# A change to a kernel

A Trainium2 kernel in raw Bass. Each change is traced through the code before it is run; then its result is given, and at the end why.

## The inputs

From the reference program:

~~~python
kernel_name = 'mk_xattn_ffn_d2_seqx_r4_b799e8'
~~~

The reference program's inputs, by name, type and shape:

~~~text
x: float32 [8, 256, 256]
ctx_1024: float32 [8, 256, 256]
mask_BxSxS2_bk1: bool [8, 256, 256]
L0_xattn_Wq: float32 [256, 256]
L0_xattn_bq: float32 [256]
L0_xattn_Wk: float32 [256, 256]
L0_xattn_bk: float32 [256]
L0_xattn_Wv: float32 [256, 256]
L0_xattn_bv: float32 [256]
L0_xattn_Wo: float32 [256, 256]
L0_xattn_bo: float32 [256]
L0_ffn_w_gate: float32 [704, 256]
L0_ffn_w_up: float32 [704, 256]
L0_ffn_w_down: float32 [256, 704]
L1_xattn_W_Q: float32 [256, 1024]
L1_xattn_W_K: float32 [256, 1024]
L1_xattn_W_V: float32 [256, 1024]
L1_xattn_W_O: float32 [1024, 256]
L1_ffn_w1: float32 [256, 1024]
L1_ffn_b1: float32 [1024]
L1_ffn_w2: float32 [1024, 256]
L1_ffn_b2: float32 [256]
~~~

## The kernel

This version passes the check below.

~~~python
from contextlib import ExitStack
import concourse.bass as bass
from concourse import mybir
F32 = mybir.dt.float32
U8 = mybir.dt.uint8
I32 = mybir.dt.int32
ALU = mybir.AluOpType
ACT = mybir.ActivationFunctionType
AX_X = mybir.AxisListType.X
P = 128
BATCH, SEQ, DM = 8, 256, 256
GROUP = 512
TILES = GROUP // P
GROUPS = BATCH * SEQ // GROUP
KC = DM // P
HEADS = 16
DK0, DK1 = 16, 64
PAD0 = 32
QUADS = HEADS * PAD0 // P
PAIRS = HEADS * DK1 // P
UNITS = HEADS * (GROUP // SEQ)
FF0, FF1 = 704, 1024
FC0 = -(-FF0 // P)
FC1 = FF1 // P
BLOCK = 16
LN_EPS = 1e-5
CLIP = 1e-12
MASKED = -1.0e30
FIX = 1.5 * 2.0 ** 15
STEP = 0.25
KNOT = 1.5 * 2.0 ** 21
DOWN = STEP / 2 - 2.0 ** -9
EXPONENT = 0x7F800000
GRID = 1.5 * 2.0 ** 22
TIES_DOWN = 1.0 + 2.0 ** -21
PRING, TRING = 5, 3
LEAD = 3
GELUS = 6
AHEAD, BEHIND = 4, 2
HALF_FF = FF0 // 2
PIECE = 384
class Jobs:
    def __init__(self):
        self.turns = [0] * 8
        self.place = {}
    def add(self, key, bank):
        self.place[key] = (bank, self.turns[bank])
        self.turns[bank] += 1
class Pass:
    def __init__(self, jobs, ahead, again, turn):
        self.jobs, self.ahead, self.again, self.turn = jobs, ahead, again, turn
    def count(self, key, done):
        bank, n = self.jobs.place[key]
        return self.turn * self.again[bank] + (self.ahead[bank] + n + done)
def jobs_layer0(with_last_layer):
    jobs = Jobs()
    for m in range(QUADS):
        jobs.add(("k0", m), 4 + m)
    for t in range(TILES):
        jobs.add(("v0", t), t)
    if with_last_layer:
        jobs_last_hidden(jobs)
    for c in range(KC):
        jobs.add(("xT0", c), 6 + c)
    for m in range(QUADS):
        jobs.add(("q0", m), m)
    if with_last_layer:
        jobs_last_out(jobs)
    for i in range(UNITS):
        jobs.add(("s0", i), i % 4)
        jobs.add(("t0", i), 4 + i % 2)
    for q in range(QUADS):
        jobs.add(("pv0", q), 6 + q % 2)
    for q in range(QUADS):
        jobs.add(("sum0", q), q)
    for t in range(TILES):
        jobs.add(("o0", t), 4 + t)
    return jobs
def jobs_last_hidden(jobs):
    for c in range(KC):
        jobs.add(("xT3", c), 4 + c)
    for m in range(FC1):
        jobs.add(("f", m), m % 4)
def jobs_last_out(jobs):
    for t in range(TILES):
        jobs.add(("o2", t), 4 + t)
def jobs_weights(weight_jobs):
    jobs = Jobs()
    for n in range(len(weight_jobs)):
        jobs.add(("w", n), n % 8)
    return jobs
def jobs_middle():
    jobs = Jobs()
    for m in range(PAIRS):
        jobs.add(("k1", m), m)
    for c in range(KC):
        jobs.add(("xT1", c), 4 + c)
    for t in range(TILES):
        for n in range(4):
            jobs.add(("gu", t, n), n)
        for n in range(2):
            jobs.add(("hT", t, n), 4 + n)
        jobs.add(("d", t), 6 + t % 2)
    for t in range(TILES):
        for n in range(2):
            jobs.add(("v1", t, n), 2 * t + n)
    for c in range(KC):
        jobs.add(("xT2", c), c)
    for m in range(PAIRS):
        jobs.add(("q1", m), (m + 2) % 8)
    for i in range(UNITS):
        jobs.add(("s1", i), i % 4)
        jobs.add(("t1", i), 4 + i % 2)
    for p in range(PAIRS):
        jobs.add(("pv1", p), 6 + p % 2)
    for t in range(TILES):
        jobs.add(("o1", t), t)
    return jobs
def jobs_last_layer():
    jobs = Jobs()
    jobs_last_hidden(jobs)
    jobs_last_out(jobs)
    return jobs
def unit0(i):
    return i // 8, i // 4 % 2, i % 4
def unit1(i):
    return i // 4, i // 2 % 2, i % 2
def xattn_ffn_twice(nc, x, ctxT, mask, wq0, bq0, wk0, bk0, wv0, bv0, wo0, wgate, wup, wdown,
                    wq1, wk1, wv1, wo1, w1, b1, w2, b2, ident, spread, out):
    up_blocks = [(w, r, c) for w in range(2) for r in range(FC0) for c in range(KC)]
    down_blocks = [(2, r, c) for r in range(KC) for c in range(FC0)]
    weight_blocks = up_blocks + down_blocks
    weight_jobs = [weight_blocks[n:n + 4] for n in range(0, len(weight_blocks), 4)]
    opening, weights, middle, crossing, closing = (
        jobs_layer0(False), jobs_weights(weight_jobs), jobs_middle(), jobs_layer0(True), jobs_last_layer())
    nothing = [0] * 8
    before_loop = [a + b for a, b in zip(opening.turns, weights.turns)]
    before_last = [a + b for a, b in zip(before_loop, middle.turns)]
    in_turn = [a + b for a, b in zip(middle.turns, crossing.turns)]
    def opening_pass():
        return Pass(opening, nothing, nothing, 0)
    def weights_pass():
        return Pass(weights, opening.turns, nothing, 0)
    def middle_pass(g):
        return Pass(middle, before_loop, in_turn, g)
    def crossing_pass(g):
        return Pass(crossing, before_last, in_turn, g)
    def closing_pass():
        return Pass(closing, before_last, in_turn, GROUPS - 1)
    with ExitStack() as ctx:
        def sb(name, shape, dt=F32):
            return ctx.enter_context(nc.sbuf_tensor(name, shape, dt))
        def sem(name):
            return ctx.enter_context(nc.semaphore(name))
        bank = [ctx.enter_context(nc.psum_tensor(f"bank{b}", [P, 512], F32)) for b in range(8)]
        wq0_s, wk0_s = sb("wq0_s", [P, KC, QUADS * P]), sb("wk0_s", [P, KC, QUADS * P])
        wv0_s, wo0_s = sb("wv0_s", [P, KC, DM]), sb("wo0_s", [P, QUADS, DM])
        wgu_s = sb("wgu_s", [P, KC, 2, FF0])
        wd_s = sb("wd_s", [P, FC0, DM])
        wq1_s, wk1_s, wv1_s = (sb(n, [P, KC, HEADS * DK1]) for n in ("wq1_s", "wk1_s", "wv1_s"))
        wo1_s = sb("wo1_s", [P, PAIRS, DM])
        w1_s, w2_s = sb("w1_s", [P, KC, FF1]), sb("w2_s", [P, FC1, DM])
        bq0_s, bk0_s, b1_s = sb("bq0_s", [P, QUADS]), sb("bk0_s", [P, QUADS]), sb("b1_s", [P, FC1])
        bv0_s, b2_s = sb("bv0_s", [P, DM]), sb("b2_s", [P, DM])
        ident_s, spread_s = sb("ident_s", [P, P]), sb("spread_s", [P, P])
        holder = sb("holder", [P, 1 + UNITS])
        minus_half = sb("minus_half", [P, TILES])
        gelu_bias = sb("gelu_bias", [P, 3])
        x_s, ctxT_s = sb("x_s", [P, TILES, DM]), sb("ctxT_s", [P, KC, GROUP])
        mask_s, maskbias = sb("mask_s", [P, 4, SEQ // 4], I32), sb("maskbias", [P, 4, SEQ])
        res_a, res_b = sb("res_a", [P, TILES, DM]), sb("res_b", [P, TILES, DM])
        xn, xnT = sb("xn", [P, TILES, DM]), sb("xnT", [P, KC, GROUP])
        ffn_out = sb("ffn_out", [P, TILES, DM])
        stats, moments = sb("stats", [P, TILES, 6]), sb("moments", [P, TILES, 2])
        var_eps, rstd = sb("var_eps", [P, TILES]), sb("rstd", [P, TILES])
        v0 = sb("v0", [P, TILES, HEADS, PAD0])
        big_q, big_k, big_v, big_c = (sb(n, [P, 8, GROUP]) for n in ("big_q", "big_k", "big_v", "big_c"))
        ring = sb("ring", [P, PRING + TRING, 2 * SEQ])
        row_max, row_sum, row_inv = (sb(n, [P, UNITS, 2]) for n in ("row_max", "row_sum", "row_inv"))
        block_max, scale, inv_scale = (sb(n, [P, TILES * DM // BLOCK]) for n in ("block_max", "scale", "inv_scale"))
        xn0 = res_a
        k0, q0 = big_k[:, 0:QUADS, :], big_k[:, QUADS:2 * QUADS, :]
        c0raw, c0 = big_c[:, 0:QUADS, :], big_c[:, QUADS:2 * QUADS, :]
        q1, k1, c1 = big_q, big_k, big_c
        v1 = big_v[:, :, :].rearrange("p (t n) c -> p t (n c)", t=TILES)
        hT = big_c[:, 0:FC0, :]
        yT = big_q
        gelu_buf = [big[:, 4 * n:4 * n + 4, :] for big in (big_v, big_c, ring) for n in range(2)]
        probs = [ring[:, n, :].rearrange("p (a k) -> p a k", a=2) for n in range(PRING)]
        probsT = [ring[:, PRING + n, :].rearrange("p (a q) -> p a q", a=2) for n in range(TRING)]
        flat_ring = ring[:, :, :].rearrange("p n c -> p (n c)")
        fp4_temps = flat_ring[:, 0:1024], flat_ring[:, 1024:2048]
        hid = [flat_ring[:, 2048 + n * FC0 * P:2048 + (n + 1) * FC0 * P] for n in range(2)]
        gate_raw = big_q[:, :, :].rearrange("p a b -> p (a b)")[:, 0:FC0 * DM].rearrange("p (r k) -> p r k", k=DM)
        up_raw = big_q[:, :, :].rearrange("p a b -> p (a b)")[:, FC0 * DM:2 * FC0 * DM].rearrange("p (r k) -> p r k", k=DM)
        down_raw = big_v[:, 0:3, :].rearrange("p a b -> p (a b)").rearrange("p (r k) -> p r k", r=KC)
        weight_temps = big_v[:, 3, :], big_v[:, 4, :]
        small_loaded, fp4_loaded, l0_loaded, l1_loaded = sem("small_loaded"), sem("fp4_loaded"), sem("l0_loaded"), sem("l1_loaded")
        x_loaded, ctx_loaded, mask_loaded = sem("x_loaded"), sem("ctx_loaded"), sem("mask_loaded")
        stored, out_free = sem("stored"), sem("out_free")
        consts_set, fp4_cleared, wquant = sem("consts_set"), sem("fp4_cleared"), sem("wquant")
        filled = [sem(f"filled{b}") for b in range(8)]
        drained = [sem(f"drained{b}") for b in range(8)]
        ln_stats, ln_moments, ln_var, ln_rstd, xn_ready = (sem(n) for n in ("ln_stats", "ln_moments", "ln_var", "ln_rstd", "xn_ready"))
        quant = sem("quant")
        max0, inv0, clipped0 = sem("max0"), sem("inv0"), sem("clipped0")
        bias_ready, exp1, inv1, norm1_dve, norm1_pool = (sem(n) for n in ("bias_ready", "exp1", "inv1", "norm1_dve", "norm1_pool"))
        silu_ready, hid_ready = sem("silu_ready"), sem("hid_ready")
        g_knot, g_line, g_low, g_high, g_relu, g_diff, y_ready = (sem(n) for n in ("g_knot", "g_line", "g_low", "g_high", "g_relu", "g_diff", "y_ready"))
        o_bias, o_round, out_ready = sem("o_bias"), sem("o_round"), sem("out_ready")
        def is_filled(at, key):
            return filled[at.jobs.place[key][0]], at.count(key, 1)
        def is_drained(at, key):
            return drained[at.jobs.place[key][0]], at.count(key, 1)
        def psum(at, key):
            return bank[at.jobs.place[key][0]]
        def fill(at, key):
            return filled[at.jobs.place[key][0]]
        def drain(at, key):
            return drained[at.jobs.place[key][0]]
        x_d = x.rearrange("(g t p) d -> g p t d", p=P, t=TILES)
        out_d = out.rearrange("(g t p) d -> g t p d", p=P, t=TILES)
        ctxT_d = ctxT.rearrange("(c p) (g n) -> g p c n", p=P, n=GROUP)
        mask_d = mask.rearrange("(g b) (a p) k -> g p (b a) k", b=2, p=P)
        block = ctx.enter_context(nc.Block())
        @block.sync
        def _(sp):
            def load_group(g):
                sp.dma_start(x_s[:], x_d[bass.ds(g, 1)].rearrange("a p t d -> p (a t) d")).then_inc(x_loaded, 16)
            def load_ctx(g):
                src = ctxT_d[bass.ds(g, 1)].rearrange("a p c n -> p (a c) n")
                sp.dma_start(ctxT_s[:], src).then_inc(ctx_loaded, 16)
            def load_mask(g):
                src = mask_d[bass.ds(g, 1)].rearrange("a p m k -> p (a m) k")
                sp.dma_start(mask_s[:], src).then_inc(mask_loaded, 16)
            def store_group(g):
                for t in range(TILES):
                    sp.wait_ge(out_ready, g * TILES + t + 1)
                    dst = out_d[bass.ds(g, 1), t].rearrange("a p d -> p (a d)")
                    sp.dma_start(dst, res_b[:, t, :]).then_inc(stored, 16)
                sp.wait_ge(stored, g * (16 * TILES) + 16 * TILES)
                sp.sem_inc(out_free, 1)
            load_ctx(0)
            load_group(0)
            for w, raw in ((wgate, gate_raw), (wup, up_raw)):
                whole = FF0 // P
                sp.dma_start(raw[:, 0:whole, :], w[0:whole * P, :].rearrange("(r p) k -> p r k", p=P)).then_inc(fp4_loaded, 16)
                sp.dma_start(raw[0:FF0 - whole * P, whole, :], w[whole * P:FF0, :]).then_inc(fp4_loaded, 16)
            sp.dma_start(down_raw[:, :, 0:FF0], wdown.rearrange("(r p) k -> p r k", p=P)).then_inc(fp4_loaded, 16)
            sp.sem_inc(out_free, 1)
            load_mask(0)
            for dst, src in ((wk1_s, wk1), (wv1_s, wv1), (wq1_s, wq1), (wo1_s, wo1), (w1_s, w1), (w2_s, w2)):
                sp.dma_start(dst[:], src.rearrange("(c p) n -> p c n", p=P)).then_inc(l1_loaded, 16)
            with sp.Fori(0, GROUPS - 1) as g:
                sp.wait_ge(ln_var, g * 4 + 2)
                load_group(g + 1)
                sp.wait_ge(bias_ready, g + 1)
                load_mask(g + 1)
                sp.wait_ge(*is_filled(middle_pass(g), ("v1", TILES - 1, 1)))
                load_ctx(g + 1)
                store_group(g)
            store_group(GROUPS - 1)
        @block.gpsimd
        def _(pool):
            pool.memset(minus_half[:], -0.5).then_inc(consts_set, 1)
            pool.memset(gelu_bias[:, 0:1], -KNOT).then_inc(consts_set, 1)
            pool.memset(gelu_bias[:, 1:2], -(KNOT - STEP)).then_inc(consts_set, 1)
            pool.memset(gelu_bias[:, 2:3], -4.0).then_inc(consts_set, 1)
            pool.memset(v0[:], 0.0).then_inc(consts_set, 1)
            pool.wait_ge(consts_set, 5)
            pool.memset(v0[:, :, :, DK0:DK0 + 1].rearrange("p t h d -> p (t h) d"), 1.0).then_inc(consts_set, 1)
            pool.wait_ge(consts_set, 6)
            def ln_power(n):
                pool.wait_ge(ln_var, n + 1)
                pool.tensor_tensor(rstd[:], var_eps[:], minus_half[:], ALU.pow).then_inc(ln_rstd, 1)
            def mask_to_bias():
                pool.tensor_scalar(maskbias[:], mask_s[:].bitcast(U8), MASKED, None, ALU.mult).then_inc(bias_ready, 1)
            def normalize_second_heads(g):
                for i in range(UNITS):
                    if unit1(i)[2] == 1:
                        pool.wait_ge(inv1, g * UNITS + i + 1)
                        for a in range(2):
                            ins = pool.tensor_tensor(probs[i % PRING][:, a, :], probs[i % PRING][:, a, :],
                                                     row_inv[:, i, a:a + 1].to_broadcast([P, SEQ]), ALU.mult)
                        ins.then_inc(norm1_pool, 1)
            def gelu_difference(g, m, buf):
                pool.wait_ge(g_high, g * FC1 + m + 1)
                pool.tensor_tensor(buf[:, 2, :], buf[:, 3, :], buf[:, 2, :], ALU.subtract).then_inc(g_diff, 1)
            def gelu_finish(g, m, buf):
                pool.wait_ge(g_relu, g * FC1 + m + 1)
                pool.wait_ge(g_line, g * (3 * FC1) + 3 * m + 3)
                pool.tensor_tensor(yT[:, m, :], buf[:, 1, :], buf[:, 0, :], ALU.add).then_inc(y_ready, 1)
            def gelu(g):
                for m in range(FC1 + 1):
                    if m < FC1:
                        gelu_difference(g, m, gelu_buf[m % GELUS])
                    if m >= 1:
                        gelu_finish(g, m - 1, gelu_buf[(m - 1) % GELUS])
            ln_power(0)
            pool.wait_ge(mask_loaded, 16)
            mask_to_bias()
            with pool.Fori(0, GROUPS - 1) as g:
                ln_power(g * 4 + 1)
                ln_power(g * 4 + 2)
                normalize_second_heads(g)
                ln_power(g * 4 + 3)
                pool.wait_ge(mask_loaded, g * 16 + 32)
                ln_power(g * 4 + 4)
                mask_to_bias()
                gelu(g)
            last = GROUPS - 1
            ln_power(last * 4 + 1)
            ln_power(last * 4 + 2)
            normalize_second_heads(last)
            ln_power(last * 4 + 3)
            gelu(last)
        @block.scalar
        def _(act):
            for dst, src in ((ident_s, ident), (spread_s, spread), (bq0_s, bq0), (bk0_s, bk0), (b1_s, b1)):
                act.dma_start(dst[:], src).then_inc(small_loaded, 16)
            for dst, src in ((bv0_s, bv0), (b2_s, b2)):
                act.dma_start(dst[:], src.partition_broadcast(P)).then_inc(small_loaded, 16)
            for dst, src in ((wk0_s, wk0), (wv0_s, wv0), (wq0_s, wq0), (wo0_s, wo0)):
                act.dma_start(dst[:], src.rearrange("(c p) n -> p c n", p=P)).then_inc(l0_loaded, 16)
            def evacuate_weights(at):
                for n, blocks in enumerate(weight_jobs):
                    key = ("w", n)
                    act.wait_ge(*is_filled(at, key))
                    for j, (w, r, c) in enumerate(blocks):
                        src = psum(at, key)[:, j * P:(j + 1) * P]
                        if w == 2:
                            dst = wd_s[:, c, r * P:(r + 1) * P]
                        else:
                            cols = min(P, FF0 - r * P)
                            dst, src = wgu_s[:, c, w, r * P:r * P + cols], src[:, 0:cols]
                        ins = act.activation(dst, src, ACT.Copy)
                    ins.then_inc(drain(at, key), 1)
            def evacuate_xT(at, s, dst):
                for c in range(KC):
                    key = (f"xT{s}", c)
                    act.wait_ge(*is_filled(at, key))
                    act.activation(dst[:, c, :], psum(at, key)[:], ACT.Copy).then_inc(drain(at, key), 1)
            def evacuate_probsT(at, s, u):
                key = (f"t{s}", u)
                act.wait_ge(*is_filled(at, key))
                act.activation(probsT[u % TRING][:, :, :].rearrange("p a q -> p (a q)"), psum(at, key)[:], ACT.Copy).then_inc(drain(at, key), 1)
            def hidden(at, m, buf):
                act.wait_ge(*is_filled(at, ("f", m)))
                act.activation(buf[:, 0, :], psum(at, ("f", m))[:], ACT.Identity, bias=b1_s[:, m:m + 1]).then_inc(drain(at, ("f", m)), 1)
            def gelu_ends(g, m, buf):
                act.wait_ge(g_knot, g * (4 * FC1) + 4 * m + 4)
                act.activation(buf[:, 3, :], buf[:, 2, :], ACT.Gelu, bias=gelu_bias[:, 0:1]).then_inc(g_low, 1)
                act.wait_ge(g_low, g * FC1 + m + 1)
                act.activation(buf[:, 2, :], buf[:, 2, :], ACT.Gelu, bias=gelu_bias[:, 1:2]).then_inc(g_high, 1)
            def gelu_above(g, m, buf):
                act.activation(buf[:, 0, :], buf[:, 0, :], ACT.Relu, bias=gelu_bias[:, 2:3]).then_inc(g_relu, 1)
            def last_layer(at, g, with_layer0):
                evacuate_xT(at, 3, xnT)
                for m in range(FC1 + AHEAD):
                    if m < FC1:
                        if m >= GELUS:
                            act.wait_ge(y_ready, g * FC1 + m - GELUS + 1)
                        hidden(at, m, gelu_buf[m % GELUS])
                    if m == 6 and with_layer0:
                        evacuate_xT(at, 0, xnT)
                    if m >= AHEAD:
                        u = m - AHEAD
                        gelu_ends(g, u, gelu_buf[u % GELUS])
                        gelu_above(g, u, gelu_buf[u % GELUS])
            def layer0_keys(at):
                for m in range(QUADS):
                    act.wait_ge(*is_filled(at, ("k0", m)))
                    act.activation(k0[:, m, :], psum(at, ("k0", m))[:], ACT.Identity, bias=bk0_s[:, m:m + 1]).then_inc(drain(at, ("k0", m)), 1)
            def layer0_heads(at, units):
                for i in range(UNITS + LEAD + 1):
                    if 0 <= i - LEAD < UNITS:
                        evacuate_probsT(at, 0, i - LEAD)
                    if i < UNITS:
                        act.wait_ge(max0, units + i + 1)
                        for a in range(2):
                            ins = act.activation(probs[i % PRING][:, a, :], psum(at, ("s0", i))[:, a * SEQ:(a + 1) * SEQ], ACT.Exp,
                                                 bias=row_max[:, i, a:a + 1], accum_out=row_sum[:, i, a:a + 1])
                        ins.then_inc(drain(at, ("s0", i)), 1)
                    if i >= 8 + LEAD and (i - LEAD) % 8 == 0:
                        quad = (i - LEAD) // 8 - 1
                        key = ("pv0", quad)
                        act.wait_ge(*is_filled(at, key))
                        act.activation(c0raw[:, quad, :], psum(at, key)[:], ACT.Copy).then_inc(drain(at, key), 1)
            def fp4_and_layer1(at, g):
                for m in range(PAIRS):
                    act.wait_ge(*is_filled(at, ("k1", m)))
                    act.activation(k1[:, m, :], psum(at, ("k1", m))[:], ACT.Copy).then_inc(drain(at, ("k1", m)), 1)
                evacuate_xT(at, 1, xnT)
                for t in range(TILES + 1):
                    if t < TILES:
                        for n in range(2):
                            act.wait_ge(*is_filled(at, ("gu", t, n)))
                            if t >= 2 and n == 0:
                                act.wait_ge(*is_filled(at, ("hT", t - 2, 1)))
                            act.activation(hid[t % 2][:, n * HALF_FF:(n + 1) * HALF_FF], psum(at, ("gu", t, n))[:, 0:HALF_FF],
                                           ACT.Silu).then_inc(drain(at, ("gu", t, n)), 1)
                    if t >= 1:
                        for n in range(2):
                            key = ("hT", t - 1, n)
                            wide = (4, FC0 - 4)[n]
                            act.wait_ge(*is_filled(at, key))
                            act.activation(hT[:, 4 * n:4 * n + wide, (t - 1) * P:t * P],
                                           psum(at, key)[:, 0:wide * P].rearrange("p (c q) -> p c q", c=wide), ACT.Copy).then_inc(drain(at, key), 1)
                for t in range(TILES):
                    act.wait_ge(*is_filled(at, ("v1", t, 0)))
                    act.activation(v1[:, t, 0:512], psum(at, ("v1", t, 0))[:], ACT.Copy).then_inc(drain(at, ("v1", t, 0)), 1)
                evacuate_xT(at, 2, xnT)
                for m in range(PAIRS):
                    act.wait_ge(*is_filled(at, ("q1", m)))
                    act.activation(q1[:, m, :], psum(at, ("q1", m))[:], ACT.Copy, scale=float(DK1) ** -0.5).then_inc(drain(at, ("q1", m)), 1)
                for i in range(UNITS + LEAD + 1):
                    if 0 <= i - LEAD < UNITS:
                        evacuate_probsT(at, 1, i - LEAD)
                    if i < UNITS:
                        act.wait_ge(*is_drained(at, ("s1", i)))
                        for a in range(2):
                            ins = act.activation(probs[i % PRING][:, a, :], probs[i % PRING][:, a, :], ACT.Exp, scale=-1.0,
                                                 bias=row_max[:, i, a:a + 1], accum_out=row_sum[:, i, a:a + 1])
                        ins.then_inc(exp1, 1)
                    if i >= 4 + LEAD and (i - LEAD) % 4 == 0:
                        pair = (i - LEAD) // 4 - 1
                        key = ("pv1", pair)
                        act.wait_ge(*is_filled(at, key))
                        act.activation(c1[:, pair, :], psum(at, key)[:], ACT.Copy).then_inc(drain(at, key), 1)
            act.wait_ge(small_loaded, 16 * 7)
            layer0_keys(opening_pass())
            evacuate_xT(opening_pass(), 0, xnT)
            layer0_heads(opening_pass(), 0)
            evacuate_weights(weights_pass())
            with act.Fori(0, GROUPS - 1) as g:
                fp4_and_layer1(middle_pass(g), g)
                layer0_keys(crossing_pass(g))
                last_layer(crossing_pass(g), g, True)
                layer0_heads(crossing_pass(g), g * UNITS + UNITS)
            last = GROUPS - 1
            fp4_and_layer1(middle_pass(last), last)
            last_layer(closing_pass(), last, False)
        @block.vector
        def _(dve):
            def blocks_of(ap, nb):
                return ap.rearrange("p (b e) -> p b e", b=nb)
            def quantize(src, n, temps, signal, done):
                nb = n // BLOCK
                bm, sc, inv = block_max[:, 0:nb], scale[:, 0:nb], inv_scale[:, 0:nb]
                val, pw = temps[0][:, 0:n], temps[1][:, 0:n]
                wide = [P, nb, BLOCK]
                dve.tensor_reduce(bm, blocks_of(src, nb), AX_X, ALU.max, apply_absolute_value=True).then_inc(signal, 1)
                dve.wait_ge(signal, done + 1)
                dve.tensor_scalar(sc, bm, 1.0 / 6.0, 1e-12, ALU.mult, ALU.max).then_inc(signal, 1)
                dve.wait_ge(signal, done + 2)
                dve.tensor_scalar(inv, sc, TIES_DOWN, None, ALU.mult).then_inc(signal, 1)
                dve.wait_ge(signal, done + 3)
                dve.reciprocal(inv, inv).then_inc(signal, 1)
                dve.wait_ge(signal, done + 4)
                dve.tensor_tensor(blocks_of(val, nb), blocks_of(src, nb), inv.unsqueeze(2).to_broadcast(wide), ALU.mult).then_inc(signal, 1)
                dve.wait_ge(signal, done + 5)
                dve.tensor_scalar(pw.bitcast(I32), val.bitcast(I32), EXPONENT, None, ALU.bitwise_and).then_inc(signal, 1)
                dve.wait_ge(signal, done + 6)
                dve.tensor_scalar(pw, pw, 1.0, GRID, ALU.max, ALU.mult).then_inc(signal, 1)
                dve.wait_ge(signal, done + 7)
                dve.tensor_tensor(val, val, pw, ALU.add).then_inc(signal, 1)
                dve.wait_ge(signal, done + 8)
                dve.tensor_tensor(val, val, pw, ALU.subtract).then_inc(signal, 1)
                dve.wait_ge(signal, done + 9)
                dve.tensor_tensor(blocks_of(src, nb), blocks_of(val, nb), sc.unsqueeze(2).to_broadcast(wide), ALU.mult).then_inc(signal, 1)
            def quantize_weights(n):
                src = weight_pieces[n]
                if n == 0:
                    dve.wait_ge(fp4_loaded, 16 * 5)
                    dve.wait_ge(fp4_cleared, 3)
                quantize(src, src.shape[-1], weight_temps, wquant, 10 * n)
            def layernorm(n, src, dst):
                for t in range(TILES):
                    dve.bn_stats(stats[:, t, :], src[:, t, :]).then_inc(ln_stats, 1)
                dve.wait_ge(ln_stats, n * TILES + TILES)
                dve.memset(holder[:, 0:1], 0.0)
                for t in range(TILES):
                    dve.bn_aggr(moments[:, t, :], stats[:, t, :]).then_inc(ln_moments, 1)
                dve.wait_ge(ln_moments, n * TILES + TILES)
                dve.tensor_scalar(var_eps[:], moments[:, :, 1], LN_EPS, None, ALU.add).then_inc(ln_var, 1)
                dve.wait_ge(ln_rstd, n + 1)
                for t in range(TILES):
                    dve.tensor_scalar(dst[:, t, :], src[:, t, :], moments[:, t, 0:1], rstd[:, t:t + 1],
                                      ALU.subtract, ALU.mult).then_inc(xn_ready, 1)
            def add_residual(at, name, before, after):
                for t in range(TILES):
                    dve.wait_ge(*is_filled(at, (name, t)))
                    dve.tensor_tensor(after[:, t, :], psum(at, (name, t))[:, 0:DM], before[:, t, :], ALU.add).then_inc(drain(at, (name, t)), 1)
                for t in range(TILES):
                    dve.wait_ge(*is_drained(at, (name, t)))
            def gelu(at, g, with_layer0):
                for m in range(FC1 + BEHIND):
                    u = m - BEHIND
                    if m < FC1:
                        buf, knot = gelu_buf[m % GELUS], g * (4 * FC1) + 4 * m
                        dve.wait_ge(*is_drained(at, ("f", m)))
                        dve.tensor_scalar(buf[:, 0, :], buf[:, 0, :], FIX, FIX, ALU.add, ALU.subtract).then_inc(g_knot, 1)
                        dve.wait_ge(g_knot, knot + 1)
                        dve.tensor_scalar(buf[:, 1, :], buf[:, 0, :], 4.0, -4.0, ALU.min, ALU.max).then_inc(g_knot, 1)
                    if u >= 0:
                        prev, line = gelu_buf[u % GELUS], g * (3 * FC1) + 3 * u
                        dve.wait_ge(g_diff, g * FC1 + u + 1)
                        dve.scalar_tensor_tensor(prev[:, 1, :], prev[:, 1, :], 1.0 / STEP, prev[:, 2, :], ALU.mult, ALU.mult).then_inc(g_line, 1)
                    if m < FC1:
                        dve.wait_ge(g_knot, knot + 2)
                        dve.tensor_scalar(buf[:, 2, :], buf[:, 1, :], DOWN, KNOT, ALU.subtract, ALU.add).then_inc(g_knot, 1)
                    if u >= 0:
                        dve.wait_ge(g_line, line + 1)
                        dve.tensor_tensor(prev[:, 1, :], prev[:, 1, :], prev[:, 3, :], ALU.add).then_inc(g_line, 1)
                    if m < FC1:
                        dve.wait_ge(g_knot, knot + 3)
                        dve.scalar_tensor_tensor(buf[:, 1, :], buf[:, 2, :], KNOT, buf[:, 1, :], ALU.subtract, ALU.subtract).then_inc(g_knot, 1)
                    if u >= 0:
                        dve.wait_ge(g_line, line + 2)
                        dve.tensor_scalar(prev[:, 1, :], prev[:, 1, :], FIX, FIX, ALU.add, ALU.subtract).then_inc(g_line, 1)
                    if with_layer0 and m >= FC1 + BEHIND - QUADS:
                        layer0_query(at, m - (FC1 + BEHIND - QUADS))
                for t in range(TILES):
                    dve.wait_ge(*is_filled(at, ("o2", t)))
                    dve.tensor_tensor(ffn_out[:, t, :], psum(at, ("o2", t))[:, 0:DM], b2_s[:], ALU.add).then_inc(drain(at, ("o2", t)), 1)
            def finish_tile(at, g, t):
                dve.wait_ge(*is_drained(at, ("o2", t)))
                dve.tensor_scalar(ffn_out[:, t, :], ffn_out[:, t, :], FIX, FIX, ALU.add, ALU.subtract).then_inc(o_round, 1)
                dve.wait_ge(o_round, g * TILES + t + 1)
                dve.tensor_tensor(res_b[:, t, :], ffn_out[:, t, :], res_b[:, t, :], ALU.add).then_inc(out_ready, 1)
            def layer0_values(at):
                for t in range(TILES):
                    dve.wait_ge(*is_filled(at, ("v0", t)))
                    dve.tensor_tensor(v0[:, t, :, 0:DK0], psum(at, ("v0", t))[:, 0:DM].rearrange("p (h d) -> p h d", d=DK0),
                                      bv0_s[:].rearrange("p (h d) -> p h d", d=DK0), ALU.add).then_inc(drain(at, ("v0", t)), 1)
            def layer0_query(at, m):
                dve.wait_ge(*is_filled(at, ("q0", m)))
                dve.tensor_scalar(q0[:, m, :], psum(at, ("q0", m))[:], bq0_s[:, m:m + 1], float(DK0) ** -0.5,
                                  ALU.add, ALU.mult).then_inc(drain(at, ("q0", m)), 1)
            def layer0_heads(at, units, finished_group):
                g = finished_group
                for i in range(UNITS + 1):
                    if i < UNITS:
                        dve.wait_ge(*is_filled(at, ("s0", i)))
                        dve.tensor_reduce(row_max[:, i, :], psum(at, ("s0", i))[:].rearrange("p (a k) -> p a k", a=2), AX_X, ALU.max,
                                          negate=True).then_inc(max0, 1)
                    if i >= 1:
                        u = i - 1
                        dve.wait_ge(*is_drained(at, ("s0", u)))
                        dve.reciprocal(row_inv[:, u, :], row_sum[:, u, :]).then_inc(inv0, 1)
                        dve.wait_ge(inv0, units + u + 1)
                        for a in range(2):
                            ins = dve.tensor_scalar(probs[u % PRING][:, a, :], probs[u % PRING][:, a, :], row_inv[:, u, a:a + 1], CLIP,
                                                    ALU.mult, ALU.max)
                        ins.then_inc(clipped0, 1)
                    if g is None:
                        if i % 2 == 0 and i // 2 + 1 < len(weight_pieces):
                            quantize_weights(i // 2 + 1)
                    elif 1 <= i <= TILES:
                        finish_tile(at, g, i - 1)
                for q in range(QUADS):
                    dve.wait_ge(*is_filled(at, ("sum0", q)))
                    dve.scalar_tensor_tensor(c0[:, q, :], psum(at, ("sum0", q))[:], 2.0, c0raw[:, q, :], ALU.subtract, ALU.mult,
                                             reverse0=True).then_inc(drain(at, ("sum0", q)), 1)
                add_residual(at, "o0", x_s, res_a)
            def fp4_and_layer1(at, g, next_group):
                layernorm(g * 4 + 1, res_a, xn)
                dve.wait_ge(xn_ready, g * (4 * TILES) + 2 * TILES)
                per_group = 10 * (1 + TILES)
                quantize(xn[:].rearrange("p t d -> p (t d)"), TILES * DM, fp4_temps, quant, g * per_group)
                for n in range(2):
                    dve.memset(hid[n][:, FF0:FC0 * P], 0.0).then_inc(fp4_cleared, 1)
                dve.wait_ge(out_free, g + 1)
                for t in range(TILES):
                    for n in range(2):
                        dve.wait_ge(*is_drained(at, ("gu", t, n)))
                        dve.wait_ge(*is_filled(at, ("gu", t, 2 + n)))
                        part = hid[t % 2][:, n * HALF_FF:(n + 1) * HALF_FF]
                        dve.tensor_tensor(part, psum(at, ("gu", t, 2 + n))[:, 0:HALF_FF], part, ALU.mult).then_inc(drain(at, ("gu", t, 2 + n)), 1)
                    for n in range(2):
                        dve.wait_ge(*is_drained(at, ("gu", t, 2 + n)))
                    if t == 0:
                        dve.wait_ge(quant, g * per_group + 10)
                    quantize(hid[t % 2][:, 0:FF0], FF0, fp4_temps, quant, g * per_group + 10 * (t + 1))
                    for u in ([t - 1] if t >= 1 else []) + ([t] if t == TILES - 1 else []):
                        dve.wait_ge(*is_filled(at, ("d", u)))
                        dve.tensor_tensor(res_b[:, u, :], psum(at, ("d", u))[:, 0:DM], res_a[:, u, :], ALU.add).then_inc(drain(at, ("d", u)), 1)
                for t in range(TILES - 2, TILES):
                    dve.wait_ge(*is_drained(at, ("d", t)))
                layernorm(g * 4 + 2, res_b, xn)
                for t in range(TILES):
                    dve.wait_ge(*is_filled(at, ("v1", t, 1)))
                    dve.tensor_copy(v1[:, t, 512:1024], psum(at, ("v1", t, 1))[:]).then_inc(drain(at, ("v1", t, 1)), 1)
                dve.wait_ge(bias_ready, g + 1)
                for i in range(UNITS + 1):
                    if i < UNITS:
                        b = unit1(i)[1]
                        dve.wait_ge(*is_filled(at, ("s1", i)))
                        dve.memset(holder[:, 1 + i:2 + i], 0.0)
                        for a in range(2):
                            ins = dve.tensor_tensor_reduce(probs[i % PRING][:, a, :], psum(at, ("s1", i))[:, a * SEQ:(a + 1) * SEQ],
                                                           maskbias[:, 2 * b + a, :], -1.0, 3.0e38, ALU.add, ALU.min,
                                                           row_max[:, i, a:a + 1])
                        ins.then_inc(drain(at, ("s1", i)), 1)
                    if i >= 1:
                        u = i - 1
                        dve.wait_ge(exp1, g * UNITS + u + 1)
                        dve.reciprocal(row_inv[:, u, :], row_sum[:, u, :]).then_inc(inv1, 1)
                        if unit1(u)[2] == 0:
                            dve.wait_ge(inv1, g * UNITS + u + 1)
                            for a in range(2):
                                ins = dve.tensor_scalar(probs[u % PRING][:, a, :], probs[u % PRING][:, a, :], row_inv[:, u, a:a + 1], None, ALU.mult)
                            ins.then_inc(norm1_dve, 1)
                if next_group is not None:
                    dve.wait_ge(x_loaded, next_group * 16 + 16)
                    layernorm(g * 4 + 3, x_s, xn0)
                    dve.wait_ge(xn_ready, g * (4 * TILES) + 4 * TILES)
                add_residual(at, "o1", res_b, res_b)
            dve.memset(down_raw[:, :, FF0:FC0 * P], 0.0).then_inc(fp4_cleared, 1)
            for raw in (gate_raw, up_raw):
                dve.memset(raw[FF0 - (FC0 - 1) * P:P, FC0 - 1, :], 0.0).then_inc(fp4_cleared, 1)
            weight_pieces = [raw.rearrange("p r k -> p (r k)")[:, n:n + PIECE] for raw in (gate_raw, up_raw) for n in range(0, FC0 * DM, PIECE)]
            weight_pieces += [down_raw[:, r, n * HALF_FF:(n + 1) * HALF_FF] for r in range(KC) for n in range(2)]
            dve.wait_ge(x_loaded, 16)
            layernorm(0, x_s, xn0)
            dve.wait_ge(small_loaded, 16 * 7)
            dve.wait_ge(consts_set, 6)
            layer0_values(opening_pass())
            quantize_weights(0)
            for m in range(QUADS):
                layer0_query(opening_pass(), m)
            layer0_heads(opening_pass(), 0, None)
            with dve.Fori(0, GROUPS - 1) as g:
                fp4_and_layer1(middle_pass(g), g, g + 1)
                layernorm(g * 4 + 4, res_b, xn)
                layer0_values(crossing_pass(g))
                gelu(crossing_pass(g), g, True)
                layer0_heads(crossing_pass(g), g * UNITS + UNITS, g)
            last = GROUPS - 1
            fp4_and_layer1(middle_pass(last), last, None)
            layernorm(last * 4 + 3, res_b, xn)
            at = closing_pass()
            gelu(at, last, False)
            for t in range(TILES):
                finish_tile(at, last, t)
        @block.tensor
        def _(pe):
            def wait_free(at, key):
                value = at.count(key, 0)
                if not (isinstance(value, int) and value == 0):
                    pe.wait_ge(drained[at.jobs.place[key][0]], value)
            def product(at, key, dst, pairs):
                wait_free(at, key)
                for n, (lhsT, rhs) in enumerate(pairs):
                    ins = pe.matmul(dst, lhsT, rhs, start=(n == 0), stop=(n == len(pairs) - 1))
                ins.then_inc(fill(at, key), 1)
            def transpose_xn(at, s, src):
                for c in range(KC):
                    key = (f"xT{s}", c)
                    wait_free(at, key)
                    for t in range(TILES):
                        ins = pe.transpose(psum(at, key)[:, t * P:(t + 1) * P], src[:, t, c * P:(c + 1) * P], ident_s[:])
                    ins.then_inc(fill(at, key), 1)
            def transpose_probs(at, key, u):
                wait_free(at, key)
                for a in range(2):
                    for c in range(2):
                        ins = pe.transpose(psum(at, key)[:, c * SEQ + a * P:c * SEQ + (a + 1) * P],
                                           probs[u % PRING][:, a, c * P:(c + 1) * P], ident_s[:])
                ins.then_inc(fill(at, key), 1)
            def transpose_weights(at):
                pe.wait_ge(wquant, 10 * (2 * FC0 * DM // PIECE + 2 * KC))
                for n, blocks in enumerate(weight_jobs):
                    key = ("w", n)
                    wait_free(at, key)
                    for j, (w, r, c) in enumerate(blocks):
                        raw = (gate_raw, up_raw, down_raw)[w]
                        ins = pe.transpose(psum(at, key)[:, j * P:(j + 1) * P], raw[:, r, c * P:(c + 1) * P], ident_s[:])
                    ins.then_inc(fill(at, key), 1)
            def last_hidden(at):
                transpose_xn(at, 3, xn)
                for c in range(KC):
                    pe.wait_ge(*is_drained(at, ("xT3", c)))
                for m in range(FC1):
                    product(at, ("f", m), psum(at, ("f", m))[:], [(w1_s[:, c, m * P:(m + 1) * P], xnT[:, c, :]) for c in range(KC)])
            def last_out(at, g):
                for t in range(TILES):
                    wait_free(at, ("o2", t))
                for m in range(FC1):
                    pe.wait_ge(y_ready, g * FC1 + m + 1)
                    for t in range(TILES):
                        key = ("o2", t)
                        ins = pe.matmul(psum(at, key)[:, 0:DM], yT[:, m, t * P:(t + 1) * P], w2_s[:, m, :], start=(m == 0), stop=(m == FC1 - 1))
                        if m == FC1 - 1:
                            ins.then_inc(fill(at, key), 1)
            def layer0_context(at):
                for m in range(QUADS):
                    product(at, ("k0", m), psum(at, ("k0", m))[:], [(wk0_s[:, c, m * P:(m + 1) * P], ctxT_s[:, c, :]) for c in range(KC)])
                for t in range(TILES):
                    product(at, ("v0", t), psum(at, ("v0", t))[:, 0:DM],
                            [(ctxT_s[:, c, t * P:(t + 1) * P], wv0_s[:, c, :]) for c in range(KC)])
            def layer0_queries(at):
                transpose_xn(at, 0, xn0)
                for c in range(KC):
                    pe.wait_ge(*is_drained(at, ("xT0", c)))
                for m in range(QUADS):
                    product(at, ("q0", m), psum(at, ("q0", m))[:], [(wq0_s[:, c, m * P:(m + 1) * P], xnT[:, c, :]) for c in range(KC)])
            def layer0_heads(at, group):
                for m in range(QUADS):
                    pe.wait_ge(*is_drained(at, ("q0", m)))
                for m in range(QUADS):
                    pe.wait_ge(*is_drained(at, ("k0", m)))
                for i in range(UNITS + LEAD + 1):
                    if i < UNITS:
                        quad, b, j = unit0(i)
                        key, rows = ("s0", i), slice(PAD0 * j, PAD0 * (j + 1))
                        wait_free(at, key)
                        for a in range(2):
                            ins = pe.matmul(psum(at, key)[:, a * SEQ:(a + 1) * SEQ], q0[rows, quad, b * SEQ + a * P:b * SEQ + (a + 1) * P],
                                            k0[rows, quad, b * SEQ:(b + 1) * SEQ], start=True, stop=True)
                        ins.then_inc(fill(at, key), 1)
                    if 0 <= i - LEAD < UNITS:
                        u = i - LEAD
                        pe.wait_ge(clipped0, group * UNITS + u + 1)
                        transpose_probs(at, ("t0", u), u)
                    if i > LEAD:
                        u = i - LEAD - 1
                        quad, b, j = unit0(u)
                        key = ("pv0", quad)
                        if u % 8 == 0:
                            wait_free(at, key)
                        pe.wait_ge(*is_drained(at, ("t0", u)))
                        for c in range(2):
                            ins = pe.matmul(psum(at, key)[PAD0 * j:PAD0 * (j + 1), b * SEQ:(b + 1) * SEQ], v0[:, 2 * b + c, 4 * quad + j, :],
                                            probsT[u % TRING][:, c, :], start=(c == 0), stop=(c == 1))
                        if u % 8 == 7:
                            ins.then_inc(fill(at, key), 1)
                for q in range(QUADS):
                    pe.wait_ge(*is_drained(at, ("pv0", q)))
                    product(at, ("sum0", q), psum(at, ("sum0", q))[:], [(spread_s[:], c0raw[:, q, :])])
                for q in range(QUADS):
                    pe.wait_ge(*is_drained(at, ("sum0", q)))
                for t in range(TILES):
                    product(at, ("o0", t), psum(at, ("o0", t))[:, 0:DM], [(c0[:, q, t * P:(t + 1) * P], wo0_s[:, q, :]) for q in range(QUADS)])
            def fp4_and_layer1(at, g):
                for m in range(PAIRS):
                    product(at, ("k1", m), psum(at, ("k1", m))[:], [(wk1_s[:, c, m * P:(m + 1) * P], ctxT_s[:, c, :]) for c in range(KC)])
                per_group = 10 * (1 + TILES)
                pe.wait_ge(quant, g * per_group + 10)
                transpose_xn(at, 1, xn)
                for c in range(KC):
                    pe.wait_ge(*is_drained(at, ("xT1", c)))
                for t in range(TILES + 1):
                    if t < TILES:
                        for n in range(4):
                            key = ("gu", t, n)
                            product(at, key, psum(at, key)[:, 0:HALF_FF],
                                    [(xnT[:, c, t * P:(t + 1) * P], wgu_s[:, c, n // 2, n % 2 * HALF_FF:(n % 2 + 1) * HALF_FF]) for c in range(KC)])
                    if t >= 1:
                        u = t - 1
                        pe.wait_ge(quant, g * per_group + 10 * (u + 2))
                        for n in range(2):
                            key = ("hT", u, n)
                            wait_free(at, key)
                            for j in range((4, FC0 - 4)[n]):
                                c = 4 * n + j
                                ins = pe.transpose(psum(at, key)[:, j * P:(j + 1) * P], hid[u % 2][:, c * P:(c + 1) * P], ident_s[:])
                            ins.then_inc(fill(at, key), 1)
                        for n in range(2):
                            pe.wait_ge(*is_drained(at, ("hT", u, n)))
                        product(at, ("d", u), psum(at, ("d", u))[:, 0:DM], [(hT[:, c, u * P:(u + 1) * P], wd_s[:, c, :]) for c in range(FC0)])
                for t in range(TILES):
                    for n in range(2):
                        product(at, ("v1", t, n), psum(at, ("v1", t, n))[:],
                                [(ctxT_s[:, c, t * P:(t + 1) * P], wv1_s[:, c, 512 * n:512 * (n + 1)]) for c in range(KC)])
                pe.wait_ge(xn_ready, g * (4 * TILES) + 3 * TILES)
                transpose_xn(at, 2, xn)
                for c in range(KC):
                    pe.wait_ge(*is_drained(at, ("xT2", c)))
                for m in range(PAIRS):
                    product(at, ("q1", m), psum(at, ("q1", m))[:], [(wq1_s[:, c, m * P:(m + 1) * P], xnT[:, c, :]) for c in range(KC)])
                for m in range(PAIRS):
                    pe.wait_ge(*is_drained(at, ("q1", m)))
                for i in range(UNITS + LEAD + 1):
                    if i < UNITS:
                        pair, b, j = unit1(i)
                        key, rows = ("s1", i), slice(DK1 * j, DK1 * (j + 1))
                        wait_free(at, key)
                        for a in range(2):
                            ins = pe.matmul(psum(at, key)[:, a * SEQ:(a + 1) * SEQ], q1[rows, pair, b * SEQ + a * P:b * SEQ + (a + 1) * P],
                                            k1[rows, pair, b * SEQ:(b + 1) * SEQ], start=True, stop=True)
                        ins.then_inc(fill(at, key), 1)
                    if 0 <= i - LEAD < UNITS:
                        u = i - LEAD
                        if unit1(u)[2] == 0:
                            pe.wait_ge(norm1_dve, g * (UNITS // 2) + u // 2 + 1)
                        else:
                            pe.wait_ge(norm1_pool, g * (UNITS // 2) + u // 2 + 1)
                        transpose_probs(at, ("t1", u), u)
                    if i > LEAD:
                        u = i - LEAD - 1
                        pair, b, j = unit1(u)
                        key = ("pv1", pair)
                        if u % 4 == 0:
                            wait_free(at, key)
                        pe.wait_ge(*is_drained(at, ("t1", u)))
                        head = 2 * pair + j
                        for c in range(2):
                            ins = pe.matmul(psum(at, key)[DK1 * j:DK1 * (j + 1), b * SEQ:(b + 1) * SEQ],
                                            v1[:, 2 * b + c, DK1 * head:DK1 * (head + 1)], probsT[u % TRING][:, c, :],
                                            start=(c == 0), stop=(c == 1))
                        if u % 4 == 3:
                            ins.then_inc(fill(at, key), 1)
                for p in range(PAIRS - 2, PAIRS):
                    pe.wait_ge(*is_drained(at, ("pv1", p)))
                for t in range(TILES):
                    product(at, ("o1", t), psum(at, ("o1", t))[:, 0:DM], [(c1[:, p, t * P:(t + 1) * P], wo1_s[:, p, :]) for p in range(PAIRS)])
            pe.wait_ge(small_loaded, 16 * 7)
            pe.wait_ge(l0_loaded, 16 * 4)
            pe.wait_ge(ctx_loaded, 16)
            layer0_context(opening_pass())
            pe.wait_ge(xn_ready, TILES)
            layer0_queries(opening_pass())
            layer0_heads(opening_pass(), 0)
            transpose_weights(weights_pass())
            pe.wait_ge(l1_loaded, 16 * 6)
            with pe.Fori(0, GROUPS - 1) as g:
                fp4_and_layer1(middle_pass(g), g)
                pe.wait_ge(ctx_loaded, g * 16 + 32)
                layer0_context(crossing_pass(g))
                pe.wait_ge(xn_ready, g * (4 * TILES) + 5 * TILES)
                last_hidden(crossing_pass(g))
                layer0_queries(crossing_pass(g))
                last_out(crossing_pass(g), g)
                layer0_heads(crossing_pass(g), g + 1)
            last = GROUPS - 1
            fp4_and_layer1(middle_pass(last), last)
            pe.wait_ge(xn_ready, last * (4 * TILES) + 4 * TILES)
            last_hidden(closing_pass())
            last_out(closing_pass(), last)
def kernel(**inputs):
    import numpy as np
    import concourse.bacc as bacc
    from concourse.bass_utils import run_bass_kernel_spmd
    given = {k: np.asarray(v) for k, v in inputs.items()}
    def head_columns(w):
        padded = np.zeros((w.shape[0], HEADS, PAD0), w.dtype)
        padded[:, :, 0:DK0] = w.reshape(w.shape[0], HEADS, DK0)
        return padded.reshape(w.shape[0], HEADS * PAD0)
    def as_columns(b):
        return b.reshape(-1, P).T
    out_rows = head_columns(given["L0_xattn_Wo"]).T.copy()
    out_rows[DK0] = given["L0_xattn_bo"]
    lane = np.arange(P)
    arrays = {
        "x": given["x"].reshape(BATCH * SEQ, DM),
        "ctxT": given["ctx_1024"].reshape(BATCH * SEQ, DM).T,
        "mask": np.ascontiguousarray(given["mask_BxSxS2_bk1"]).view(np.int32),
        "wq0": head_columns(given["L0_xattn_Wq"].T),
        "bq0": as_columns(head_columns(given["L0_xattn_bq"][None, :])[0]),
        "wk0": head_columns(given["L0_xattn_Wk"].T),
        "bk0": as_columns(head_columns(given["L0_xattn_bk"][None, :])[0]),
        "wv0": given["L0_xattn_Wv"].T,
        "bv0": given["L0_xattn_bv"],
        "wo0": out_rows,
        "wgate": given["L0_ffn_w_gate"],
        "wup": given["L0_ffn_w_up"],
        "wdown": given["L0_ffn_w_down"],
        "wq1": given["L1_xattn_W_Q"],
        "wk1": given["L1_xattn_W_K"],
        "wv1": given["L1_xattn_W_V"],
        "wo1": given["L1_xattn_W_O"],
        "w1": given["L1_ffn_w1"],
        "b1": as_columns(given["L1_ffn_b1"]),
        "w2": given["L1_ffn_w2"],
        "b2": given["L1_ffn_b2"],
        "ident": np.eye(P, dtype=np.float32),
        "spread": (lane[:, None] == lane[None, :] // PAD0 * PAD0 + DK0).astype(np.float32),
    }
    nc = bacc.Bacc("TRN2", target_bir_lowering=False, num_devices=1)
    args = {}
    for name, a in arrays.items():
        arrays[name] = np.ascontiguousarray(a)
        args[name] = nc.dram_tensor(name, a.shape, mybir.dt.from_np(a.dtype), kind="ExternalInput").ap()
    args["out"] = nc.dram_tensor("out", (BATCH * SEQ, DM), F32, kind="ExternalOutput").ap()
    xattn_ffn_twice(nc, **args)
    result = run_bass_kernel_spmd(nc, [arrays], core_ids=[0])
    return result.results[0]["out"].reshape(BATCH, SEQ, DM)
~~~

## The check

Each version is built for the chip and then run in the instruction-level simulator with its race detector on. The run must end, and the outputs must be finite and agree with the reference within bounds. A version can fail by a data race, a semaphore race, a deadlock, NaN or inf, wrong values, a read of memory that it has not written, or a refusal by the build. The simulator fills memory that was never written with NaN and refuses most reads of bytes that still belong to an earlier tile.

## Change 1, to the kernel above

~~~diff
--- before.py
+++ after.py
@@ -36,7 +36,7 @@
 PRING, TRING = 5, 3
 LEAD = 3
 GELUS = 6
-AHEAD, BEHIND = 4, 2
+AHEAD, BEHIND = 5, 2
 HALF_FF = FF0 // 2
 PIECE = 384
 class Jobs:
@@ -361,7 +361,7 @@
                         if m >= GELUS:
                             act.wait_ge(y_ready, g * FC1 + m - GELUS + 1)
                         hidden(at, m, gelu_buf[m % GELUS])
-                    if m == 6 and with_layer0:
+                    if m == 8 and with_layer0:
                         evacuate_xT(at, 0, xnT)
                     if m >= AHEAD:
                         u = m - AHEAD
~~~

### Trace

1. The diff, hunk by hunk.
 - Hunk 1: `AHEAD, BEHIND = 5, 2` raises AHEAD from 4 to 5. AHEAD is read only in the ScalarE `last_layer`: the range `FC1 + AHEAD`, the test `m >= AHEAD`, and `u = m - AHEAD`. It touches the timing of `g_low`, `g_high`, `g_relu` and the six `gelu_buf` slots.
 - Hunk 2: `if m == 8 and with_layer0` moves `evacuate_xT(at, 0, xnT)` from m = 6 to m = 8. It touches `xnT`, banks 6 and 7 (`jobs.add(("xT0", c), 6 + c)`) and their drained counts.

2. The new ScalarE order, FC1 = 8, AHEAD = 5, m from 0 to 12, first group (g = 0).
 - m = 0..4: hidden(0)..hidden(4), nothing else.
 - m = 5: hidden(5), then gelu_ends(0) and gelu_above(0).
 - m = 6: `act.wait_ge(y_ready, g * FC1 + m - GELUS + 1)` with value 1, then hidden(6), gelu_ends(1), gelu_above(1).
 - m = 7: wait y_ready 2, hidden(7), gelu_ends(2).
 - m = 8: xT0, gelu_ends(3). m = 12: gelu_ends(7).
 Each u from 0 to 7 is covered once, so the counts still total 8 per group.

3. Hunk 2: is `xnT` overwritten too early or too late? The hidden products f0..f7 read `xnT`, holding xT3, and PE issues all of them in `last_hidden` before `layer0_queries`. The fill of xT0 is attached to transposes that come after those matmuls, and the PSUM page of the Trainium skill says matmuls start and complete in program order. So `is_filled(("xT0", c))` implies that the f reads are over, and m = 8 is later than m = 6. PE needs the xT0 drain before the q0 products, and `last_out` follows those; y_ready does not depend on `last_out`. No fault arises from this move by itself.

4. Can the wait at m = 6 be met? y_ready is incremented only in GpSimd's `gelu_finish`. The GpSimd loop is `for m in range(FC1 + 1)`, with `gelu_difference(g, m, ...)` first and `gelu_finish(g, m - 1, ...)` after it.
 - Pool m = 0: difference(0), waiting `g_high` >= 1.
 - Pool m = 1: difference(1), waiting `g_high` >= 2, and only then finish(0), which gives y_ready = 1.
 Hence y_ready 1 needs g_high 2.

5. Where does g_high reach 2? The increment is on the second Gelu of gelu_ends(u), one per u. With the new AHEAD, gelu_ends(0) runs at ScalarE m = 5 and gives 1. gelu_ends(1) runs at m = 6, below the wait for y_ready 1 in the same iteration. The one ScalarE stream cannot pass that wait, so g_high stays at 1.

6. The old count, as a comparison: with AHEAD = 4, gelu_ends(1) ran at m = 5, so g_high was 2 before the wait at m = 6. At m = 7 the wait for y_ready 2 needed difference(2), hence g_high 3, given by gelu_ends(2) at m = 6. That fitted with no iteration to spare; the new order is one short.

7. Might another engine break the ring? VectorE at m = 2 waits g_diff 1, which Pool m = 0 supplies, and issues the three line steps of u = 0, so g_line reaches 3. At m = 3 it waits g_diff 2, which is Pool's difference(1), also blocked. PE computes f6 and f7 as soon as f2 and f3 are drained, then stops on xT0's drain at ScalarE m = 8. None of these increments g_high or y_ready.

8. The base of the counts in g = 0 is zero on both semaphores, and no earlier phase increments either. The opening pass does not call `last_layer`, so the stop comes in the first trip of the loop, with ScalarE waiting y_ready >= 1 and Pool waiting g_high >= 2.

9. Weighing: the xnT move is ordered by xT0's fill. The ring of ScalarE m = 6 → y_ready 1 → Pool difference(1) → g_high 2 → ScalarE gelu_ends(1) closes on every schedule, with no dependence on timing. No race or wrong value is seen before it. The forecast is a deadlock in the first group's final GELU layer.

Verdict before the run: it deadlocks (chance of passing: 2 in 100).

### Result

The version deadlocked.

~~~text
DeadlockException: Deadlock detected!
simulate(): machine quiescent with 8 timeline(s) still parked — deadlock:
  Core 0: ACT waits for PL, PL waits for ACT.
  The program has branches, so an instruction said to be still to come may never run.
  Core 0: ACT is stuck at I-1126 (RegisterAlu, just before kernel.py:349): y_ready (Sem150) is 0 and must be >= 1. PL I-289 (TensorTensor, kernel.py:292) would add 1, but comes 2 instructions after I-282, where PL is stuck; 15 more instructions would add to it.
  Core 0: PL is stuck at I-282 (TensorTensor, kernel.py:288): g_high (Sem147) is 1 and must be >= 2. ACT I-1122 (Activation, kernel.py:354) adds 1 on each pass of its loop, and ACT is stuck in that loop at I-1126; 15 more instructions would add to it.
  Core 0: PE is stuck at I-5697 (EventSemaphore, just before kernel.py:655): drained6 (Sem126) is 16 and must be >= 17. ACT I-720 (Activation, kernel.py:392) adds 1 on each pass of its loop, and ACT is stuck in that loop at I-1126; 24 more instructions would add to it.
  Core 0: DVE is stuck at I-3121 (TensorScalarPtr, kernel.py:508): g_diff (Sem149) is 1 and must be >= 2. PL I-278 (TensorTensor, kernel.py:288) adds 1 on each pass of its loop, and PL is stuck in that loop at I-282; 15 more instructions would add to it.
  Core 0: SP is stuck at I-7116 (FusedRegOps, just before kernel.py:240): out_ready (Sem153) is 0 and must be >= 1. DVE I-3282 (TensorTensor, kernel.py:530) would add 1, but comes
~~~

## Trying a fix

Steps 4 and 5 hold: ACT stands at y_ready 0, needing 1, and PL at g_high 1, needing 2. The repair must let `gelu_finish` of one block precede the next block's `gelu_difference`; swapping them on GpSimd keeps AHEAD at 5 and the later xT0.

~~~diff
--- before.py
+++ after.py
@@ -293,8 +293,8 @@
             def gelu(g):
                 for m in range(FC1 + 1):
+                    if m >= 1:
+                        gelu_finish(g, m - 1, gelu_buf[(m - 1) % GELUS])
                     if m < FC1:
                         gelu_difference(g, m, gelu_buf[m % GELUS])
-                    if m >= 1:
-                        gelu_finish(g, m - 1, gelu_buf[(m - 1) % GELUS])
             ln_power(0)
             pool.wait_ge(mask_loaded, 16)
~~~

Block 0 now finishes on g_relu 1 and g_line 3, both reachable before ScalarE's wait at m = 6. Block 1 needs g_high 2 from m = 6, before the wait at m = 7. VectorE's first `layer0_query` waits for xT0 at m = 8, which needs only earlier VectorE steps. All totals stay the same. Slot reuse remains behind y_ready, which follows g_line 3 and thus the difference. A hidden ordering race is the small remaining risk. Chance of passing: 93 in 100.

The patched version passed the check.

The run confirms that the swap cures the deadlock with the later xT0 kept; it was not run on a chip. It adds no wait, but `gelu_difference` of block m now queues behind `gelu_finish` of block m - 1, and so behind its waits on `g_relu` and `g_line`. "must let `gelu_finish`" is too strong: `AHEAD, BEHIND = 4, 2` would also open the ring, at the cost of the longer lag. With the swap, 5 leaves no spare iteration.

## Why change 1 failed

The rule comes from the code. With the difference issued first on GpSimd, ScalarE's wait at m needs gelu_ends(m - 5), while iteration m - 1 has supplied gelu_ends(m - 1 - AHEAD), so `AHEAD` can be at most 4. The passing kernel's 4 met that exactly.

A chip would hang too (not run): the Trainium skill's page on debugging hangs lists unsatisfiable semaphore waits as a cause.

The trace in hindsight. The forecast was right. Step 4 decided it, with step 5. Step 6's old count recounts. Step 7's side stops agree with the message: VectorE at g_diff, and PE at the xT0 drain, which is 15 drains of bank 6 before the crossing pass, one for k0 and one for xT0. Step 3's finding on `xnT` was not settled by the first run, since ScalarE never reached m = 8; the patched version keeps that move and passed, which agrees with it.

To carry over. When the lag between two stages of a software pipeline grows, take the first trip whose buffer-reuse wait is active and trace that count back through every engine, including steps the other engine issues first; check that the last increment needed comes before the wait in the waiting engine's own order.
